# A change to a kernel

A Trainium2 kernel in raw Bass. Each change is traced through the code before it is run; then its result is given, and at the end why.

## The inputs

From the reference program:

~~~python
kernel_name = 'mk_decoder_postln_d1_seqx_r8_18f8ac'
~~~

The reference program's inputs, by name, type and shape:

~~~text
x: float32 [4, 256, 256]
ctx_1024: float32 [4, 256, 128]
L0_attn_wq: float32 [256, 256]
L0_attn_wk: float32 [256, 256]
L0_attn_wv: float32 [256, 256]
L0_attn_wo: float32 [256, 256]
L0_attn_rel_pos: float32 [127, 8]
L0_xattn_in_proj_w: float32 [256, 128]
L0_xattn_conv_w: float32 [256, 1, 4]
L0_xattn_conv_b: float32 [256]
L0_xattn_x_proj_w: float32 [40, 256]
L0_xattn_dt_proj_w: float32 [256, 8]
L0_xattn_dt_proj_b: float32 [256]
L0_xattn_A_log: float32 [256, 16]
L0_xattn_D: float32 [256]
L0_ffn_Wr: float32 [256, 4]
L0_ffn_br: float32 [4]
L0_ffn_Wg: float32 [4, 256, 1024]
L0_ffn_Wu: float32 [4, 256, 1024]
L0_ffn_Wd: float32 [4, 1024, 256]
~~~

## The kernel

This version passes the check below. Parts that the changes do not touch are left out, as marked.

~~~python
from contextlib import ExitStack
import concourse.bass as bass
from concourse import mybir
F32 = mybir.dt.float32
BF16 = mybir.dt.bfloat16
F16 = mybir.dt.float16
I32 = mybir.dt.int32
U32 = mybir.dt.uint32
ALU = mybir.AluOpType
ACT = mybir.ActivationFunctionType
AX = mybir.AxisListType
P = 128
BATCH, SEQ, DM = 4, 256, 256
TOK = BATCH * SEQ
TT = TOK // P
KT = DM // P
HEADS, DH = 32, 8
HALF = 512
DC = 128
STATES, TAPS, RANK = 16, 4, 8
# ... lines 21 to 24 left out
QUADS = HEADS // 4
VW = DH + 1
SPREAD = 2 * SEQ - 1
EXPERTS, DFF = 4, 1024
FT = DFF // P
SLOTS = TT + EXPERTS - 1
EPS = 1e-5
# ... lines 32 to 38 stand in the diff
    with ExitStack() as stack:
        def sb(name, shape, dt=F32):
            return stack.enter_context(nc.sbuf_tensor(name, shape, dt))
        def sem(name):
            return stack.enter_context(nc.semaphore(name))
        def dram(name, shape, dt):
            return nc.dram_tensor(name, shape, dt, kind="Internal").ap()
# ... lines 46 to 52 stand in the diff
        woT = sb("woT", [P, KT, DM])
        vaug = sb("vaug", [P, TT, HEADS, VW])
# ... lines 55 to 57 left out
        yT = sb("yT", [P, KT, TOK])
        wr_s = sb("wr_s", [P, KT, EXPERTS])
        br_s = sb("br_s", [P, EXPERTS])
        stats = sb("stats", [P, TT, 6])
        mv = sb("mv", [P, TT, 2])
        rstd = sb("rstd", [P, TT])
        nwt = sb("nwt", [P, TT])
        veps = sb("veps", [P, TT])
        ARENA = 41 * 1024
        arena = sb("arena", [P, ARENA])
        top = [0]
        def carve(cols, *shape, dt=F32, rows=P):
            a = arena[0:rows, top[0]:top[0] + cols]
            top[0] += cols
            assert top[0] <= ARENA, top[0]
            if dt != F32:
                a = a.bitcast(dt)
            if len(shape) == 2:
                a = a.rearrange("p (a b) -> p a b", a=shape[0])
            if len(shape) == 3:
                a = a.rearrange("p (a b c) -> p a b c", a=shape[0], b=shape[1])
            return a
        stacks = [carve(HEADS // 2 * SEQ // 2, HEADS // 2, SEQ, dt=BF16) for _ in range(4)]
        qst, kst = stacks[0::2], stacks[1::2]
        stacks_top = top[0]
        prob = [carve(4 * SEQ) for _ in range(4)]
        ctxS = [carve(QUADS * SEQ, QUADS, SEQ) for _ in range(2)]
        ctxn = carve(DM)
        ctxnT = carve(KT * P, KT, P)
        negm = [carve(2 * HEADS, 2, HEADS) for _ in range(2)]
# ... lines 88 to 93 stand in the diff
        wg_s = carve(EXPERTS * KT * DFF)
# ... lines 95 to 101 stand in the diff
        dtu = carve(KT * TOK, KT, TOK)
        bc3 = carve(TOK, 2, TOK, dt=BF16, rows=96)
        sel = carve(STATES * P // 2, STATES, P, dt=BF16, rows=96)
# ... lines 105 to 113 stand in the diff
        ctxT = carve(TOK)
        top[0] = stacks_top
# ... lines 116 to 129 left out
        assert top[0] <= weights_at - 256
        top[0] = weights_at
# ... lines 132 to 138 stand in the diff
        top[0] = weights_at
        spt = carve(KT * TOK, KT, TOK)
        top[0] = dtu_at
        wT = carve(3 * KT * DM, 3 * KT, DM)
        inw = carve(KT * DC, KT, DC)
        inwT = carve(DM)
        assert top[0] <= dtu_at + KT * TOK
# ... lines 146 to 158 stand in the diff
        gate_w = carve(TT)
        oh = carve(TT * EXPERTS, TT, EXPERTS)
# ... lines 161 to 165 left out
        thr = carve(TT)
# ... lines 167 to 170 left out
        ones32 = carve(32)
        pos = carve(TT)
        slot_no = carve(SLOTS)
        e_cmp = carve(SLOTS)
        e_of = carve(SLOTS)
        e_int = carve(SLOTS, dt=I32)
# ... lines 177 to 197 stand in the diff
        ld_w = sem("ld_w")
        ld_misc = sem("ld_misc")
        consts = sem("consts")
# ... lines 201 to 204 left out
        u_ready = sem("u_ready")
        split_ready = sem("split_ready")
# ... lines 207 to 218 stand in the diff
        dve_mark = sem("dve_mark")
# ... lines 220 to 226 stand in the diff
        diag_out = sem("diag_out")
        hank_in = sem("hank_in")
# ... lines 229 to 236 left out
        b_scores = sem("b_scores")
        p_ready = sem("p_ready")
        pv_done = sem("pv_done")
        pv_out = sem("pv_out")
        tail_pe = sem("tail_pe")
        tail_dve = sem("tail_dve")
# ... lines 243 to 265 stand in the diff
        ge_ready = sem("ge_ready")
        h_ready = sem("h_ready")
# ... lines 268 to 295 left out
        def _(sp):
# ... lines 297 to 335 left out
            def send_max(b):
                sp.wait_ge(m_ready, b + 1)
                for hh in range(2):
                    sp.dma_start(qst[b % 2][64 * hh + ROWS:64 * hh + ROWS + 1, :, :],
                                 negmT[16 * hh:16 * hh + 16, :]).then_inc(m_in, 16)
            for b in range(2):
                sp.wait_ge(ones_rows, b + 1)
# ... lines 343 to 345 left out
            sp.wait_ge(scan_in, 1)
            sp.wait_ge(split_ready, BATCH)
            def load_gate_up(dst, src, e):
# ... lines 349 to 372 stand in the diff
            g = nc.gpsimd
            order = [0]
            def link(ins):
                order[0] += 1
                ins.then_inc(pool_order, 1)
                pool.wait_ge(pool_order, order[0])
            link(g.memset(identf[:, :], 0.0))
            g.affine_select(out=identf[:, :], in_=identf[:, :], compare_op=ALU.not_equal, fill=1.0, base=0,
                            pattern=[[-1, P]], channel_multiplier=1).then_inc(consts, 1)
# ... lines 382 to 385 left out
            g.affine_select(out=flip[:, :], in_=flip[:, :], compare_op=ALU.not_equal, fill=1.0, base=-(P - 1),
                            pattern=[[1, P]], channel_multiplier=1)
            link(g.memset(sel, 0.0))
            for k in range(3):
                link(g.affine_select(out=sel, in_=sel, compare_op=ALU.not_equal, fill=1.0, base=-32 * k,
                                     pattern=[[-1, STATES], [0, P]], channel_multiplier=1))
            g.memset(vaug[:, :, :, DH:VW], 1.0)
            link(g.memset(rows_s[:, :, :], 0.0))
            for buf in range(2):
                if buf:
                    pool.wait_ge(pe_fill, F_Q)
                for lo in (32, 96):
                    ins = g.memset(kst[buf][lo:lo + 32, :, :], 1.0)
                    link(ins)
# ... lines 400 to 405 stand in the diff
                    wait_evac(pool, F_C + b // 2)
                link(g.tensor_copy(bc3[:, :, cols], bcf[:, :, cols]))
                link(g.tensor_tensor(bcf[:, :, cols], bcf[:, :, cols], bc3[:, :, cols], ALU.subtract))
                link(g.tensor_copy(bc3[32:64, :, cols], bcf[32:64, :, cols]))
                link(g.tensor_copy(bc3[64:96, :, cols], bcf[64:96, :, cols]))
                link(g.tensor_tensor(bc3[64:96, :, cols], bcf[64:96, :, cols], bc3[64:96, :, cols], ALU.subtract))
# ... lines 412 to 447 stand in the diff
            def begin(j):
                if j >= 8:
                    wait_evac(pe, j - 8)
                return j % 8
            pe.wait_ge(consts, 1)
# ... lines 453 to 523 left out
            project_u(F_C, xpC, 96)
            wait_evac(pe, FILLS - 1)
# ... lines 526 to 532 stand in the diff
                    last = mm(ps[:, 4 + m % 2, i * SEQ:(i + 1) * SEQ], sel[:, n, :],
                              bc3[:, i, b * SEQ:(b + 1) * SEQ], start=True, stop=True)
                last.then_inc(bc_ready, 1)
            pe.wait_ge(hank_ready, 1)
            def scores_a(b, pair, qt, n):
                bank = n % 2
                hh, h0 = pair // 8, 2 * pair % 16
# ... lines 540 to 577 left out
            def misc_begin():
                if misc[0]:
                    pe.wait_ge(tail_dve, misc[0])
                misc[0] += 1
            def turn_max(b):
                pe.wait_ge(a_max, 32 * (b + 1))
                misc_begin()
                for qt in range(KT):
                    last = nc.tensor.transpose(ps[0:HEADS, 7, qt * P:(qt + 1) * P], negm[b % 2][:, qt, :],
                                               identf[:, :])
                last.then_inc(tail_pe, 1)
            def tail(b, step):
                qt, k = step // 4, step % 4
                if k < 2:
                    pe.wait_ge(pv_out, QUADS * (b + 1) + 1)
                misc_begin()
                if k < 2:
                    for i in range(4):
                        last = nc.tensor.transpose(ps[:, 7, i * P:(i + 1) * P],
                                                   ctxS[b % 2][:, 4 * k + i, qt * P:(qt + 1) * P], identf[:, :])
                elif k == 2:
                    for i in range(KT):
                        last = nc.tensor.transpose(ps[:, 7, i * P:(i + 1) * P], ctxn[:, i * P:(i + 1) * P],
                                                   identf[:, :])
                else:
                    for i in range(KT):
# ... lines 604 to 609 stand in the diff
                    scores_a(*unit)
            turn_max(0)
            spread(0)
            for b in range(BATCH):
                pe.wait_ge(m_in, 32 * (b + 1))
                for qd in range(QUADS):
                    if qd in (0, 4) and b + 1 < BATCH:
                        pe.wait_ge(stack_in[(b + 1) % 2][qd // 4], 16 * 12 * ((b + 1) // 2 + 1))
                    for i in range(4):
# ... lines 619 to 622 left out
                            scores_a(*unit)
# ... lines 624 to 658 stand in the diff
            mm(ps[:, 5, 0:EXPERTS * TT], ltri, oh_cols, start=True, stop=True)
            mm(ps[:, 6, 0:EXPERTS * TT], ones_b, oh_cols, start=True, stop=True).then_inc(count_pe, 1)
# ... lines 661 to 680 stand in the diff
                            last = mm(ps[:, b0 + fh, :], xcur[:, k, :],
                                      w[:, bass.ds((e * KT + k) * DFF + fh * HALF, HALF)], start=(k == 0), stop=(k == KT - 1))
                last.then_inc(gu_done, 1)
            def turn_h(s):
                pe.wait_ge(h_ready, s + 1)
                for f in range(FT):
                    last = nc.tensor.transpose(ps[:, 4 + f // 4, (f % 4) * P:(f % 4 + 1) * P],
                                               hcur[:, f * P:(f + 1) * P], identf[:, :])
                last.then_inc(ht_pe, 1)
            def down(s, e):
                pe.wait_ge(ht_ready, s + 1)
                pe.wait_ge(z_ready, s + 1)
                for f in range(FT):
                    last = mm(ps[:, 6, 0:DM], hT[:, f, :], wd_s[:, bass.ds((e * FT + f) * DM, DM)], start=(f == 0),
                              stop=(f == FT - 1))
# ... lines 696 to 707 stand in the diff
            A = nc.scalar.activation
# ... lines 709 to 711 left out
            for j in range(2):
                bank = filled(F_CTX + j)
                A(ctxT[:, j * HALF:(j + 1) * HALF], ps[:, bank, :], ACT.Copy).then_inc(act_evac, 1)
            bank = filled(F_DTW)
            A(dtwT, ps[0:RANK, bank, 0:DM], ACT.Copy).then_inc(act_evac, 1)
            act.wait_ge(consts, 2)
# ... lines 718 to 756 left out
            for j in range(4):
                bank = filled(F_V + j)
                A(vaug[:, 2 * j:2 * j + 2, :, 0:DH].rearrange("p t h d -> p (t h) d"),
                  ps[:, bank, :].rearrange("p (h d) -> p h d", d=DH), ACT.Copy).then_inc(act_evac, 1)
            for i, f in enumerate((F_B, F_C)):
                for hf in range(2):
                    bank = filled(f + hf)
                    A(bcf[:, i, hf * HALF:(hf + 1) * HALF], ps[0:96, bank, :], ACT.Copy).then_inc(act_evac, 1)
            def decay(m):
                b, n = m // STATES, m % STATES
                act.wait_ge(scanned, m + 1 if m >= 4 else 4)
                for k in range(KT):
                    A(dA[m % 4][:, k, 1:SEQ], dts[:, k, b * SEQ + 1:(b + 1) * SEQ], ACT.Exp,
                      scale=acol[:, k, n:n + 1]).then_inc(da_ready, 1)
# ... lines 771 to 776 stand in the diff
                if slot >= 2:
                    act.wait_ge(pv_done, slot - 1)
                A(prob[2 * (slot % 2) + kt][:, pr * HALF:(pr + 1) * HALF], ps[:, 2 + n % 2, :],
# ... lines 780 to 817 stand in the diff
            put_hT(SLOTS - 1)
        @block.vector
        def _(dve):
            v = nc.vector
            order = [0]
            def link(ins):
                order[0] += 1
                ins.then_inc(dve_order, 1)
                dve.wait_ge(dve_order, order[0])
            R = RANK + 2 * STATES
            dve.wait_ge(consts, 2)
# ... lines 829 to 888 left out
            dve.sem_inc(pv_out, 1)
            dve.sem_inc(scan_in, 1)
            def inject(m):
                b = m // STATES
                dve.wait_ge(bc_ready, m + 1)
                v.tensor_tensor(dBu[m % 2], dtu[:, :, b * SEQ:(b + 1) * SEQ],
                                ps[:, 4 + m % 2, 0:SEQ].rearrange("p (o l) -> p o l", o=1)
                                .broadcast_to([P, KT, SEQ]), ALU.mult).then_inc(dbu_ready, 1)
            def scan(m):
                flat = "p k l -> p (k l)"
                dve.wait_ge(dbu_ready, m + 1)
                dve.wait_ge(da_ready, 2 * m + 2)
# ... lines 901 to 922 stand in the diff
                dve.wait_ge(tail_pe, misc[0])
            def put_max(b):
                misc_filled()
                if b:
                    dve.wait_ge(m_in, 32 * b)
                link(v.tensor_scalar_mul(negmT, ps[0:HEADS, 7, 0:SEQ], -1.0))
                dve.sem_inc(m_ready, 1)
                dve.sem_inc(tail_dve, 1)
            def tail(b, step):
                qt, k = step // 4, step % 4
                misc_filled()
                if k < 2:
                    quad = ps[:, 7, :].rearrange("p (h c) -> p h c", c=32)
                    link(v.reciprocal(rcp.rearrange("p (h o) -> p h o", o=1), quad[:, :, DH:VW]))
                    v.tensor_tensor(ctxn[:, k * P:(k + 1) * P].rearrange("p (h d) -> p h d", d=DH),
                                    quad[:, :, 0:DH],
                                    rcp.rearrange("p (h o) -> p h o", o=1).broadcast_to([P, 16, DH]),
                                    ALU.mult).then_inc(tail_dve, 1)
                elif k == 2:
                    v.tensor_copy(ctxnT.rearrange("p k t -> p (k t)"), ps[:, 7, 0:DM]).then_inc(tail_dve, 1)
                else:
                    t = 2 * b + qt
                    v.tensor_tensor(xres[:, t, :], xres[:, t, :], ps[:, 7, 0:DM], ALU.add).then_inc(tail_dve, 1)
# ... lines 946 to 951 stand in the diff
            put_max(0)
            for b in range(BATCH):
                for qd in range(QUADS):
                    for i in range(4):
# ... lines 956 to 958 left out
                        for unit in quarter(a_units(b + 1, qd), i):
# ... lines 960 to 1021 stand in the diff
            link(v.tensor_tensor(lg, lg, lmax3, ALU.subtract))
# ... lines 1023 to 1026 left out
                link(v.tensor_tensor(run, run, oh[:, :, e], ALU.max))
            dve.sem_inc(oh_ready, 1)
# ... lines 1029 to 1036 stand in the diff
            link(v.tensor_copy(total.rearrange("p e t -> p (e t)"), ps[:, 6, 0:EXPERTS * TT]))
            for e in range(EXPERTS):
# ... lines 1039 to 1053 left out
            for t in range(TT):
                v.tensor_scalar(onehot[t], iota16, pos[:, t:t + 1], None, ALU.is_equal).then_inc(hot_ready, 1)
            link(v.tensor_scalar(e_of, slot_no, tile0[:, 1:2], None, ALU.is_ge))
            for e in range(2, EXPERTS):
                link(v.scalar_tensor_tensor(out=e_of, in0=slot_no, scalar=tile0[:, e:e + 1], in1=e_of,
# ... lines 1059 to 1072 stand in the diff
                    ins.then_inc(row_order, 1)
# ... lines 1074 to 1080 stand in the diff
                step(v.bn_aggr(mv[:, 0, :], stats[:, 0, :]))
                dve.sem_inc(z_ready, 1)
# ... lines 1083 to 1089 left out
                v.tensor_scalar(row, zrow, mv[:, 0, 0:1], rs, ALU.subtract, ALU.mult).then_inc(row_ready, 1)
            dve.sem_inc(row_ready, 1)
# ... lines 1092 to 1117 left out
~~~

## The check

Each version is built for the chip and then run in the instruction-level simulator with its race detector on. The run must end, and the outputs must be finite and agree with the reference within bounds. A version can fail by a data race, a semaphore race, a deadlock, NaN or inf, wrong values, a read of memory that it has not written, or a refusal by the build. The simulator fills memory that was never written with NaN and refuses most reads of bytes that still belong to an earlier tile.

## Change 1, to the kernel above

~~~diff
--- before.py
+++ after.py
@@ -32,7 +32,6 @@
 LOG1P = [1.0, -0.499998927, 0.333297104, -0.249516159, 0.196632743, -0.152696669, 0.105436236, -0.0563736148,
          0.0195425283, -0.00317605701]
 RSQRT_SEED = 0x5F3759DF
-XW = DM + 4
 FAR = 2048
 def decoder_layer(nc, x, ctx_in, wq, wk, wv, wo, rel_pos, in_proj_w, conv_w, conv_b, x_proj_w, dt_proj_w,
                   dt_proj_b, A_log, D, Wr, br, Wg, Wu, Wd, out):
@@ -46,7 +45,7 @@
         diag_d = dram("diag_d", (1, SPREAD), F32)
         qp_d = [dram(f"qp{i}_d", (DM, TOK), BF16) for i in range(3)]
         kp_d = [dram(f"kp{i}_d", (DM, TOK), BF16) for i in range(3)]
-        x2_d = dram("x2_d", (TOK, XW), F32)
+        x2_d = dram("x2_d", (TOK, DM), F32)
         xres = sb("xres", [P, TT, DM])
         identf = sb("identf", [P, P])
         flip = sb("flip", [P, P], F16)
@@ -88,6 +87,7 @@
         negmT = carve(SEQ // 2, dt=BF16, rows=HEADS)
         rcp = carve(16)
         acol = carve(KT * STATES, KT, STATES)
+        lg = carve(TT * EXPERTS, TT, EXPERTS)
         weights_at = stacks_top + 4096 + 4096 + 1024
         assert top[0] <= weights_at
         top[0] = weights_at
@@ -95,7 +95,7 @@
         wu_s = carve(EXPERTS * KT * DFF)
         wd_s = carve(EXPERTS * FT * DM)
         weights_end = top[0]
-        late_at = weights_at + EXPERTS * KT * DFF + 2 * KT * DFF
+        late_at = weights_at + (EXPERTS + 1) * KT * DFF
         top[0] = late_at
         dts = carve(KT * TOK, KT, TOK)
         dtu_at = top[0]
@@ -105,9 +105,14 @@
         tiles_at = top[0]
         dA = [carve(HALF, KT, SEQ) for _ in range(4)]
         dBu = [carve(HALF, KT, SEQ) for _ in range(2)]
-        hst = [carve(HALF, KT, SEQ) for _ in range(2)]
-        prod = [carve(HALF, KT, SEQ) for _ in range(4)]
-        assert top[0] <= weights_end
+        hst = [carve(HALF, KT, SEQ) for _ in range(4)]
+        crow = [carve(SEQ) for _ in range(2)]
+        gate_at = weights_end - 3 * KT * SEQ
+        assert top[0] <= gate_at and gate_at >= weights_end - FT * DM
+        top[0] = gate_at
+        sg = carve(KT * SEQ, KT, SEQ)
+        gated = carve(KT * SEQ, KT, SEQ)
+        x2T = carve(KT * SEQ, KT, SEQ)
         top[0] = stacks_top // 2
         w_raw = carve(4 * KT * DM, 4 * KT, DM)
         ctx_tok = carve(TT * DC, TT, DC)
@@ -132,7 +137,6 @@
         xin = carve(KT * BATCH * PB, KT, BATCH, PB)
         u = carve(KT * TOK, KT, TOK)
         ta = carve(KT * TOK, KT, TOK)
-        tb = carve(KT * TOK, KT, TOK)
         bcf = carve(2 * TOK, 2, TOK, rows=96)
         dtlow = carve(TOK, rows=RANK)
         assert top[0] <= late_at
@@ -146,13 +150,9 @@
         top[0] = tiles_at
         rest = [carve(KT * TOK, KT, TOK) for _ in range(2)]
         xT = carve(KT * TOK, KT, TOK)
+        tb = carve(KT * TOK, KT, TOK)
         assert top[0] <= weights_end
         top[0] = 0
-        sg = carve(TT * DM, TT, DM)
-        gated = carve(TT * DM, TT, DM)
-        x2T = carve(KT * TOK, KT, TOK)
-        x2 = carve(TT * XW, TT, XW)
-        lg = carve(TT * EXPERTS, TT, EXPERTS)
         ex = carve(TT * EXPERTS, TT, EXPERTS)
         lmax = carve(TT)
         lsum = carve(TT)
@@ -177,21 +177,20 @@
         idx = carve(SLOTS, dt=U32)
         ltri = carve(P // 2, dt=BF16)
         ones_b = carve(P // 2, dt=BF16)
-        tokid = carve(TT, dt=F16)[:, 0:TT]
+        tokg = carve(2 * TT * 2, TT, 4, dt=F16)
+        gslot = carve(SLOTS)
         iota16 = carve(SLOTS * P // 2, dt=F16)
-        assert top[0] <= weights_at, (top[0], weights_at)
-        top[0] = 0
+        assert top[0] <= stacks_top // 2
+        top[0] = stacks_top // 2
         onehot = [carve(SLOTS * P // 2, dt=F16) for _ in range(TT)]
-        assert top[0] <= 3 * TT * DM
-        rows_s = sb("rows_s", [P, SLOTS, XW])
-        top[0] = 0
-        xsT = carve(KT * SLOTS * P, KT, SLOTS * P)
+        xrow = carve(DM)
         xcur = carve(KT * P, KT, P)
         ge = carve(DFF)
         hcur = carve(DFF)
         hT = carve(FT * P, FT, P)
         zrow = carve(DM)
         assert top[0] <= weights_at
+        rows_s = sb("rows_s", [P, SLOTS, DM])
         ps = stack.enter_context(nc.psum_tensor("ps", [P, 8, HALF], F32))
         ld_ctx = sem("ld_ctx")
         ld_x = sem("ld_x")
@@ -207,12 +206,13 @@
         dbu_ready = sem("dbu_ready")
         row_order = sem("row_order")
         sp_exp = sem("sp_exp")
+        c_ready = sem("c_ready")
+        hc_ready = sem("hc_ready")
         a_exp = sem("a_exp")
         scan_in = sem("scan_in")
         bc_ready = sem("bc_ready")
         da_ready = sem("da_ready")
         scanned = sem("scanned")
-        prod_ready = sem("prod_ready")
         y_added = sem("y_added")
         pe_mark = sem("pe_mark")
         act_mark = sem("act_mark")
@@ -220,7 +220,6 @@
         dve_order = sem("dve_order")
         act_order = sem("act_order")
         pool_order = sem("pool_order")
-        mixer_done = sem("mixer_done")
         part_ready = [[sem(f"part_ready{n}{i}") for i in range(3)] for n in range(2)]
         part_out = [sem(f"part_out{i}") for i in range(3)]
         diag_ready = sem("diag_ready")
@@ -243,23 +242,19 @@
         x1_ready = sem("x1_ready")
         sg_ready = sem("sg_ready")
         gated_ready = sem("gated_ready")
-        back_pe = sem("back_pe")
         x2_ready = sem("x2_ready")
-        x2t_pe = sem("x2t_pe")
-        x2t_out = sem("x2t_out")
-        logit_pe = sem("logit_pe")
         logit_dve = sem("logit_dve")
         gate_exp = sem("gate_exp")
         oh_ready = sem("oh_ready")
         count_pe = sem("count_pe")
         hot_ready = sem("hot_ready")
         idx_pe = sem("idx_pe")
-        x2_full = sem("x2_full")
         x2_out = sem("x2_out")
         idx_ready = sem("idx_ready")
         rows_in = [sem(f"rows_in{s}") for s in range(SLOTS)]
-        xs_pe = sem("xs_pe")
-        xs_out = sem("xs_out")
+        xrow_ready = sem("xrow_ready")
+        xt_pe = sem("xt_pe")
+        last_wd = sem("last_wd")
         w_in = sem("w_in")
         xcur_ready = sem("xcur_ready")
         gu_done = sem("gu_done")
@@ -349,24 +344,33 @@
                 for k in range(KT):
                     sp.dma_start(dst[:, (e * KT + k) * DFF:(e * KT + k + 1) * DFF],
                                  src[e, k * P:(k + 1) * P, :]).then_inc(w_in, 16)
-            early = [(wg_s, Wg, e) for e in range(EXPERTS)] + [(wu_s, Wu, e) for e in range(2)]
+            early = [(wg_s, Wg, e) for e in range(EXPERTS)] + [(wu_s, Wu, 0)]
+            def load_down(e):
+                sp.dma_start(wd_s[:, e * FT * DM:(e + 1) * FT * DM].rearrange("p (k f) -> p k f", k=FT),
+                             Wd[e].rearrange("(k p) f -> p k f", p=P)).then_inc(w_in, 16)
+            def store_x2(b):
+                sp.wait_ge(x2_ready, b + 1)
+                sp.dma_start(x2_d.rearrange("(t p) c -> p t c", p=P)[:, 2 * b:2 * b + 2, :],
+                             xres[:, 2 * b:2 * b + 2, :]).then_inc(x2_out, 16)
             for b in range(BATCH):
                 for hh in range(2):
+                    if hh == 1 and b + 1 < BATCH:
+                        send_max(b + 1)
                     if b + 2 < BATCH:
                         sp.wait_ge(b_scores, 4 * (QUADS * b + 4 * (hh + 1)))
                         load_stack(b + 2, hh)
                     if early:
                         load_gate_up(*early.pop(0))
-                if b + 1 < BATCH:
-                    send_max(b + 1)
+                if b:
+                    store_x2(b - 1)
             sp.wait_ge(y_added, STATES * BATCH)
-            for e in range(2, EXPERTS):
+            for e in range(1, EXPERTS):
                 load_gate_up(wu_s, Wu, e)
-            for e in range(EXPERTS):
-                sp.dma_start(wd_s[:, e * FT * DM:(e + 1) * FT * DM].rearrange("p (k f) -> p k f", k=FT),
-                             Wd[e].rearrange("(k p) f -> p k f", p=P)).then_inc(w_in, 16)
-            sp.wait_ge(x2_full, 1)
-            sp.dma_start(x2_d.rearrange("(t p) c -> p t c", p=P), x2).then_inc(x2_out, 16)
+            for e in range(EXPERTS - 1):
+                load_down(e)
+            store_x2(BATCH - 1)
+            sp.wait_ge(oh_ready, 1)
+            load_down(EXPERTS - 1)
             sp.wait_ge(out_done, 16 * SLOTS)
         @block.gpsimd
         def _(pool):
@@ -400,6 +404,21 @@
                 pool.sem_inc(ones_rows, 1)
                 if buf == 0:
                     pool.sem_inc(consts, 1)
+            def routing_constants():
+                pool.wait_ge(b_scores, 4 * 3 * QUADS)
+                link(g.iota(thr, pattern=[[P, TT]], base=0, channel_multiplier=0,
+                            allow_small_or_imprecise_dtypes=True))
+                link(g.iota(slot_no, pattern=[[1, SLOTS]], base=0, channel_multiplier=0,
+                            allow_small_or_imprecise_dtypes=True))
+                link(g.iota(iota16, pattern=[[1, SLOTS * P]], base=0, channel_multiplier=0,
+                            allow_small_or_imprecise_dtypes=True))
+                link(g.iota(tokg[:, :, 0], pattern=[[P, TT]], base=-FAR, channel_multiplier=1,
+                            allow_small_or_imprecise_dtypes=True))
+                link(g.memset(ones32, 1.0))
+                link(g.memset(ones_b, 1.0))
+                link(g.memset(ltri, 1.0))
+                g.affine_select(out=ltri, in_=ltri, compare_op=ALU.is_gt, fill=0.0, base=0,
+                                pattern=[[1, P]], channel_multiplier=-1).then_inc(consts, 1)
             for b in range(BATCH):
                 cols = slice(b * SEQ, (b + 1) * SEQ)
                 if b % 2 == 0:
@@ -412,36 +431,49 @@
                 pool.sem_inc(split_ready, 1)
             for m in range(STATES * BATCH):
                 b = m // STATES
-                pool.wait_ge(prod_ready, m + 1)
+                if m == 3 * STATES + 8:
+                    routing_constants()
+                h = hst[m % 4]
+                pool.wait_ge(scanned, m + 5)
+                pool.wait_ge(c_ready, m + 1)
+                g.tensor_tensor(h, h, crow[m % 2].rearrange("p (o l) -> p o l", o=1).broadcast_to([P, KT, SEQ]),
+                                ALU.mult).then_inc(hc_ready, 1)
+                pool.wait_ge(hc_ready, m + 1)
                 y = yT[:, :, b * SEQ:(b + 1) * SEQ]
                 if m:
                     pool.wait_ge(y_added, m)
-                g.tensor_tensor(y, y, prod[m % 4], ALU.add).then_inc(y_added, 1)
-            pool.wait_ge(x1_ready, 1)
-            g.iota(thr, pattern=[[P, TT]], base=0, channel_multiplier=0, allow_small_or_imprecise_dtypes=True)
-            g.iota(slot_no, pattern=[[1, SLOTS]], base=0, channel_multiplier=0,
-                   allow_small_or_imprecise_dtypes=True)
-            g.iota(iota16, pattern=[[1, SLOTS * P]], base=0, channel_multiplier=0,
-                   allow_small_or_imprecise_dtypes=True)
-            g.iota(tokid, pattern=[[P, TT]], base=-FAR, channel_multiplier=1,
-                   allow_small_or_imprecise_dtypes=True)
-            g.memset(ones32, 1.0)
-            g.memset(ones_b, 1.0)
-            link(g.memset(ltri, 1.0))
-            g.affine_select(out=ltri, in_=ltri, compare_op=ALU.is_gt, fill=0.0, base=0,
-                            pattern=[[1, P]], channel_multiplier=-1).then_inc(consts, 1)
-            pool.wait_ge(x2_out, 16)
-            pool.wait_ge(idx_ready, 1)
-            for s in range(SLOTS):
+                g.tensor_tensor(y, y, h, ALU.add).then_inc(y_added, 1)
+            def gather(s):
                 g.indirect_dma_start(out=rows_s[:, s, :], out_offset=None, in_=x2_d,
                                      in_offset=bass.IndirectOffsetOnAxis(ap=idx[:, s:s + 1], axis=0),
                                      bounds_check=TOK - 1, oob_is_err=False).then_inc(rows_in[s], 16)
-            for s in range(SLOTS):
+            def hand_row(s):
+                pool.wait_ge(rows_in[s], 16)
+                if s:
+                    pool.wait_ge(xt_pe, s)
+                g.tensor_copy(xrow, rows_s[:, s, :]).then_inc(xrow_ready, 1)
+            def scatter(s):
                 pool.wait_ge(row_ready, s + 2)
                 g.indirect_dma_start(out=out.rearrange("b s d -> (b s) d"),
                                      out_offset=bass.IndirectOffsetOnAxis(ap=idx[:, s:s + 1], axis=0),
-                                     in_=rows_s[:, s, 0:DM], in_offset=None,
+                                     in_=rows_s[:, s, :], in_offset=None,
                                      bounds_check=TOK - 1, oob_is_err=False).then_inc(out_done, 16)
+            pool.wait_ge(x2_out, 16 * BATCH)
+            pool.wait_ge(idx_ready, 1)
+            for s in range(3):
+                gather(s)
+            hand_row(0)
+            for s in range(3, 7):
+                gather(s)
+            hand_row(1)
+            for s in range(7, SLOTS):
+                gather(s)
+            for s in range(2, SLOTS):
+                hand_row(s)
+                if s >= 3:
+                    scatter(s - 3)
+            for s in range(SLOTS - 3, SLOTS):
+                scatter(s)
         @block.tensor
         def _(pe):
             mm = nc.tensor.matmul
@@ -526,7 +558,7 @@
             def spread(m):
                 b, n = m // STATES, m % STATES
                 if m >= 2:
-                    pe.wait_ge(prod_ready, m - 1)
+                    pe.wait_ge(c_ready, m - 1)
                 if n == 0:
                     pe.wait_ge(split_ready, b + 1)
                 for i in range(2):
@@ -604,6 +636,29 @@
                         last = mm(ps[:, 7, 0:DM], ctxnT[:, i, :], woT[:, i, :], start=(i == 0),
                                   stop=(i == KT - 1))
                 last.then_inc(tail_pe, 1)
+            def turn_back(b):
+                pe.wait_ge(gated_ready, b + 1)
+                misc_begin()
+                for i in range(4):
+                    lt, k = i // 2, i % 2
+                    last = nc.tensor.transpose(ps[:, 7, i * P:(i + 1) * P], gated[:, k, lt * P:(lt + 1) * P],
+                                               identf[:, :])
+                last.then_inc(tail_pe, 1)
+            def turn_x2(b):
+                pe.wait_ge(x2_ready, b + 1)
+                misc_begin()
+                for i in range(4):
+                    k, lt = i // 2, i % 2
+                    last = nc.tensor.transpose(ps[:, 7, i * P:(i + 1) * P], xres[:, 2 * b + lt, k * P:(k + 1) * P],
+                                               identf[:, :])
+                last.then_inc(tail_pe, 1)
+            def route(b):
+                misc_begin()
+                for lt in range(2):
+                    for k in range(KT):
+                        last = mm(ps[:, 7, lt * EXPERTS:(lt + 1) * EXPERTS], x2T[:, k, lt * P:(lt + 1) * P],
+                                  wr_s[:, k, :], start=(k == 0), stop=(k == KT - 1))
+                last.then_inc(tail_pe, 1)
             for hh in range(2):
                 pe.wait_ge(stack_in[0][hh], 16 * 12)
                 for unit in [u_ for qd in range(QUADS) for u_ in a_units(0, qd) if u_[1] // 8 == hh]:
@@ -624,35 +679,22 @@
                         scores_b(b, qd, i // 2, i % 2)
                         if i == 1 and (b or qd):
                             weigh(b - (qd == 0), (qd - 1) % QUADS)
-                    if qd == 7 and b + 1 < BATCH:
-                        turn_max(b + 1)
-                    if b and qd >= 1:
-                        for step in ([qd - 1] if qd < 7 else [6, 7]):
-                            tail(b - 1, step)
+                        if b and 1 <= qd <= 4 and i % 2 == 1:
+                            tail(b - 1, 2 * (qd - 1) + i // 2)
+                        if b and (qd, i) == (5, 3):
+                            turn_back(b - 1)
+                        if b and (qd, i) == (6, 3):
+                            turn_x2(b - 1)
+                        if b + 1 < BATCH and (qd, i) == (7, 1):
+                            turn_max(b + 1)
+                        if b and (qd, i) == (7, 3):
+                            route(b - 1)
             weigh(BATCH - 1, QUADS - 1)
             for step in range(8):
                 tail(BATCH - 1, step)
-            pe.wait_ge(gated_ready, 1)
-            for j in range(4):
-                for i in range(4):
-                    t, k = 2 * j + i // 2, i % 2
-                    b, lt = t // 2, t % 2
-                    last = nc.tensor.transpose(ps[:, j, i * P:(i + 1) * P],
-                                               gated[:, k * BATCH + b, lt * P:(lt + 1) * P], identf[:, :])
-                last.then_inc(back_pe, 1)
-            pe.wait_ge(x2_ready, 1)
-            for j in range(4):
-                for i in range(4):
-                    t = 4 * (j % 2) + i
-                    last = nc.tensor.transpose(ps[:, j, i * P:(i + 1) * P],
-                                               x2[:, t, (j // 2) * P:(j // 2 + 1) * P], identf[:, :])
-                last.then_inc(x2t_pe, 1)
-            pe.wait_ge(x2t_out, 4)
-            for t in range(TT):
-                for k in range(KT):
-                    last = mm(ps[:, 4, t * EXPERTS:(t + 1) * EXPERTS], x2T[:, k, t * P:(t + 1) * P], wr_s[:, k, :],
-                              start=(k == 0), stop=(k == KT - 1))
-            last.then_inc(logit_pe, 1)
+            turn_back(BATCH - 1)
+            turn_x2(BATCH - 1)
+            route(BATCH - 1)
             pe.wait_ge(oh_ready, 1)
             pe.wait_ge(consts, 4)
             oh_cols = ohb.rearrange("p e t -> p (e t)")
@@ -661,20 +703,18 @@
             pe.wait_ge(hot_ready, TT)
             for s in range(SLOTS):
                 for t in range(TT):
-                    last = mm(ps[:, 7, s:s + 1], onehot[t][:, s * P:(s + 1) * P], tokid[:, t:t + 1],
+                    last = mm(ps[:, 7, 4 * s:4 * s + 3], onehot[t][:, s * P:(s + 1) * P], tokg[:, t, 0:3],
                               start=(t == 0), stop=(t == TT - 1))
             last.then_inc(idx_pe, 1)
-            for j in range(2 * ((SLOTS + 3) // 4)):
-                k, s0 = j % 2, 4 * (j // 2)
-                for i in range(min(4, SLOTS - s0)):
-                    pe.wait_ge(rows_in[s0 + i], 16)
-                    last = nc.tensor.transpose(ps[:, j, i * P:(i + 1) * P],
-                                               rows_s[:, s0 + i, k * P:(k + 1) * P], identf[:, :])
-                last.then_inc(xs_pe, 1)
-            pe.wait_ge(xs_out, 6)
-            pe.wait_ge(w_in, 16 * 20)
+            def turn_x(s):
+                pe.wait_ge(xrow_ready, s + 1)
+                pe.wait_ge(xcur_ready, s + 1)
+                for k in range(KT):
+                    last = nc.tensor.transpose(ps[:, 7, k * P:(k + 1) * P], xrow[:, k * P:(k + 1) * P],
+                                               identf[:, :])
+                last.then_inc(xt_pe, 1)
             def gate_up(s, e):
-                pe.wait_ge(xcur_ready, s + 1)
+                pe.wait_ge(xcur_ready, s + 2)
                 for w, b0 in ((wg_s, 0), (wu_s, 2)):
                     for fh in range(2):
                         for k in range(KT):
@@ -696,12 +736,20 @@
                 last.then_inc(y_done, 1)
             def expert_of(s):
                 return pe.value_load(e_int[0:1, bass.ds(s, 1)], min_val=0, max_val=EXPERTS - 1)
+            pe.wait_ge(idx_ready, 1)
+            turn_x(0)
+            pe.wait_ge(w_in, 16 * 20)
             gate_up(0, expert_of(0))
+            turn_x(1)
             turn_h(0)
-            with pe.Fori(1, SLOTS) as s:
+            with pe.Fori(1, SLOTS - 1) as s:
                 gate_up(s, expert_of(s))
+                turn_x(s + 1)
                 down(s - 1, expert_of(s - 1))
                 turn_h(s)
+            gate_up(SLOTS - 1, expert_of(SLOTS - 1))
+            down(SLOTS - 2, expert_of(SLOTS - 2))
+            turn_h(SLOTS - 1)
             down(SLOTS - 1, expert_of(SLOTS - 1))
         @block.scalar
         def _(act):
@@ -771,6 +819,19 @@
             act.wait_ge(scan_in, 1)
             decay(0)
             decay(1)
+            def take_c(m):
+                act.wait_ge(dbu_ready, m + 1)
+                if m >= 2:
+                    act.wait_ge(hc_ready, m - 1)
+                A(crow[m % 2], ps[:, 4 + m % 2, SEQ:2 * SEQ], ACT.Copy).then_inc(c_ready, 1)
+            def copy_context(n):
+                act.wait_ge(pv_done, n + 1)
+                if n >= 2 * QUADS and n % QUADS == 0:
+                    act.wait_ge(x1_ready, n // QUADS - 1)
+                A(ctxS[n // QUADS % 2][:, n % QUADS, :], ps[:, 6, 0:SEQ], ACT.Copy).then_inc(pv_out, 1)
+            def squash(b):
+                act.wait_ge(x1_ready, b + 1)
+                A(sg, xres[:, 2 * b:2 * b + 2, :], ACT.Tanh, scale=0.5).then_inc(sg_ready, 1)
             for n in range(4 * QUADS * BATCH):
                 slot, kt, pr = n // 4, n // 2 % 2, n % 2
                 act.wait_ge(b_scores, n + 1)
@@ -780,38 +841,35 @@
                   ACT.Exp).then_inc(p_ready, 1)
                 if n % 2 == 0 and n // 2 + 2 < STATES * BATCH:
                     decay(n // 2 + 2)
-            act.wait_ge(x1_ready, 1)
-            A(sg, xres[:, :, :], ACT.Silu).then_inc(sg_ready, 1)
-            for j in range(4):
-                act.wait_ge(x2t_pe, j + 1)
-                A(x2T[:, j // 2, (j % 2) * HALF:(j % 2 + 1) * HALF], ps[:, j, :], ACT.Copy).then_inc(x2t_out, 1)
+                if n % 2 == 1:
+                    take_c(n // 2)
+                if n % 4 == 1 and slot:
+                    copy_context(slot - 1)
+                if slot // QUADS and slot % QUADS == 5 and n % 4 == 0:
+                    squash(slot // QUADS - 1)
+            copy_context(QUADS * BATCH - 1)
+            squash(BATCH - 1)
             act.wait_ge(logit_dve, 1)
             A(ex, lg, ACT.Exp).then_inc(gate_exp, 1)
-            for j in range(2 * ((SLOTS + 3) // 4)):
-                k, s0 = j % 2, 4 * (j // 2)
-                w = min(4, SLOTS - s0) * P
-                act.wait_ge(xs_pe, j + 1)
-                A(xsT[:, k, s0 * P:s0 * P + w], ps[:, j, 0:w], ACT.Copy).then_inc(xs_out, 1)
-            act.wait_ge(xs_out, 6)
             def take_x(s):
-                A(xcur, xsT[:, :, bass.ds(s * P, P)], ACT.Copy).then_inc(xcur_ready, 1)
+                act.wait_ge(xt_pe, s + 1)
+                act.wait_ge(gu_done, s + 1)
+                A(xcur.rearrange("p k t -> p (k t)"), ps[:, 7, 0:DM], ACT.Copy).then_inc(xcur_ready, 1)
             def silu_gate(s):
-                act.wait_ge(gu_done, s + 1)
+                act.wait_ge(gu_done, s + 2)
                 A(ge, ps[:, 0:2, :].rearrange("p b c -> p (b c)"), ACT.Silu).then_inc(ge_ready, 1)
             def put_hT(s):
                 act.wait_ge(ht_pe, s + 1)
                 A(hT.rearrange("p f t -> p (f t)"), ps[:, 4:6, :].rearrange("p b c -> p (b c)"),
                   ACT.Copy).then_inc(ht_ready, 1)
+            act.sem_inc(xcur_ready, 1)
+            act.sem_inc(gu_done, 1)
             take_x(0)
             silu_gate(0)
-            act.wait_ge(gu_done, 1)
-            act.sem_inc(act_mark, 1)
             take_x(1)
             put_hT(0)
             with act.Fori(1, SLOTS - 1) as s:
                 silu_gate(s)
-                act.wait_ge(gu_done, s + 1)
-                act.sem_inc(act_mark, 1)
                 take_x(s + 1)
                 put_hT(s)
             silu_gate(SLOTS - 1)
@@ -901,22 +959,11 @@
                 v.tensor_tensor_scan(out=hst[m % 2].rearrange(flat), data0=dA[m % 4].rearrange(flat),
                                      data1=dBu[m % 2].rearrange(flat), initial=0.0, op0=ALU.mult,
                                      op1=ALU.add).then_inc(scanned, 1)
-            def read_out(m):
-                dve.wait_ge(scanned, m + 5)
-                if m >= 4:
-                    dve.wait_ge(y_added, m - 3)
-                v.tensor_tensor(prod[m % 4], hst[m % 2],
-                                ps[:, 4 + m % 2, SEQ:2 * SEQ].rearrange("p (o l) -> p o l", o=1)
-                                .broadcast_to([P, KT, SEQ]), ALU.mult).then_inc(prod_ready, 1)
             def maxima(b, pair, qt, n):
                 dve.wait_ge(a_scores, n + 1)
                 v.tensor_reduce(negm[b % 2][:, qt, 2 * pair:2 * pair + 2],
                                 ps[:, n % 2, :].rearrange("p (h k) -> p h k", h=2), axis=AX.X,
                                 op=ALU.max).then_inc(a_max, 1)
-            def copy_context(b, qd):
-                n = QUADS * b + qd
-                dve.wait_ge(pv_done, n + 1)
-                v.tensor_copy(ctxS[b % 2][:, qd, :], ps[:, 6, 0:SEQ]).then_inc(pv_out, 1)
             misc = [0]
             def misc_filled():
                 misc[0] += 1
@@ -946,6 +993,51 @@
                     dve.wait_ge(tail_dve, misc[0])
                     link(v.bn_stats(stats[:, t, :], xres[:, t, :]))
                     link(v.bn_aggr(mv[:, t, :], stats[:, t, :]))
+            def normalise(b):
+                two = slice(2 * b, 2 * b + 2)
+                vb, rb, wb = veps[:, two], rstd[:, two], nwt[:, two]
+                link(v.tensor_scalar_add(vb, mv[:, two, 1], EPS))
+                link(v.tensor_scalar(rb.bitcast(I32), vb.bitcast(I32), 1, None, ALU.logical_shift_right))
+                link(v.tensor_scalar(rb.bitcast(I32), rb.bitcast(I32), -1.0, float(RSQRT_SEED), ALU.mult, ALU.add))
+                link(v.tensor_scalar_mul(vb, vb, -0.5))
+                for _ in range(3):
+                    link(v.tensor_tensor(wb, rb, rb, ALU.mult))
+                    link(v.tensor_tensor(wb, wb, vb, ALU.mult))
+                    link(v.scalar_tensor_tensor(out=rb, in0=wb, scalar=1.5, in1=rb, op0=ALU.add, op1=ALU.mult))
+                for t in (2 * b, 2 * b + 1):
+                    ins = v.tensor_scalar(xres[:, t, :], xres[:, t, :], mv[:, t, 0:1], rstd[:, t:t + 1],
+                                          ALU.subtract, ALU.mult)
+                link(ins)
+            def finish_x1(b):
+                normalise(b)
+                dve.sem_inc(x1_ready, 1)
+            def gate(b):
+                dve.wait_ge(sg_ready, b + 1)
+                dve.wait_ge(y_added, STATES * (b + 1))
+                link(v.scalar_tensor_tensor(out=sg, in0=sg, scalar=1.0, in1=xres[:, 2 * b:2 * b + 2, :], op0=ALU.add,
+                                            op1=ALU.mult))
+                v.scalar_tensor_tensor(out=gated, in0=sg, scalar=0.5, in1=yT[:, :, b * SEQ:(b + 1) * SEQ],
+                                       op0=ALU.mult, op1=ALU.mult).then_inc(gated_ready, 1)
+            def finish_x2(b):
+                misc_filled()
+                both = xres[:, 2 * b:2 * b + 2, :].rearrange("p t d -> p (t d)")
+                link(v.tensor_tensor(both, both, ps[:, 7, :], ALU.add))
+                dve.sem_inc(tail_dve, 1)
+                for t in (2 * b, 2 * b + 1):
+                    link(v.bn_stats(stats[:, t, :], xres[:, t, :]))
+                for t in (2 * b, 2 * b + 1):
+                    link(v.bn_aggr(mv[:, t, :], stats[:, t, :]))
+                normalise(b)
+                dve.sem_inc(x2_ready, 1)
+            def put_x2(b):
+                misc_filled()
+                v.tensor_copy(x2T.rearrange("p k t -> p (k t)"), ps[:, 7, :]).then_inc(tail_dve, 1)
+            def put_logits(b):
+                misc_filled()
+                v.tensor_tensor(lg[:, 2 * b:2 * b + 2, :],
+                                ps[:, 7, 0:2 * EXPERTS].rearrange("p (t e) -> p t e", e=EXPERTS),
+                                br_s[:, :].rearrange("p (o e) -> p o e", o=1).broadcast_to([P, 2, EXPERTS]),
+                                ALU.add).then_inc(tail_dve, 1)
             for qd in range(QUADS):
                 for unit in a_units(0, qd):
                     maxima(*unit)
@@ -960,62 +1052,28 @@
                             maxima(*unit)
                         if i % 2 == 0:
                             scan(m)
-                        else:
-                            read_out(m)
-                        if i == 1 and (b or qd):
-                            copy_context(b - (qd == 0), (qd - 1) % QUADS)
-                    if qd == 7 and b + 1 < BATCH:
-                        put_max(b + 1)
-                    if b and qd >= 1:
-                        for step in ([qd - 1] if qd < 7 else [6, 7]):
-                            tail(b - 1, step)
-            copy_context(BATCH - 1, QUADS - 1)
+                        if b and 1 <= qd <= 4 and i % 2 == 1:
+                            tail(b - 1, 2 * (qd - 1) + i // 2)
+                        if b and (qd, i) == (4, 3):
+                            finish_x1(b - 1)
+                        if b and (qd, i) == (5, 1):
+                            gate(b - 1)
+                        if b and (qd, i) == (6, 0):
+                            finish_x2(b - 1)
+                        if b and (qd, i) == (7, 0):
+                            put_x2(b - 1)
+                        if b + 1 < BATCH and (qd, i) == (7, 1):
+                            put_max(b + 1)
+                        if b and (qd, i) == (7, 3):
+                            put_logits(b - 1)
             for step in range(8):
                 tail(BATCH - 1, step)
-            def inverse_root():
-                link(v.tensor_scalar_add(veps[:, :], mv[:, :, 1], EPS))
-                link(v.tensor_scalar(rstd[:, :].bitcast(I32), veps[:, :].bitcast(I32), 1, None,
-                                     ALU.logical_shift_right))
-                link(v.tensor_scalar(rstd[:, :].bitcast(I32), rstd[:, :].bitcast(I32), -1.0, float(RSQRT_SEED),
-                                     ALU.mult, ALU.add))
-                link(v.tensor_scalar_mul(veps[:, :], veps[:, :], -0.5))
-                for _ in range(3):
-                    link(v.tensor_tensor(nwt[:, :], rstd[:, :], rstd[:, :], ALU.mult))
-                    link(v.tensor_tensor(nwt[:, :], nwt[:, :], veps[:, :], ALU.mult))
-                    link(v.scalar_tensor_tensor(out=rstd[:, :], in0=nwt[:, :], scalar=1.5, in1=rstd[:, :],
-                                                op0=ALU.add, op1=ALU.mult))
-            def normalise(dst):
-                inverse_root()
-                for t in range(TT):
-                    link(v.tensor_scalar(dst(t), xres[:, t, :], mv[:, t, 0:1], rstd[:, t:t + 1], ALU.subtract,
-                                         ALU.mult))
-            normalise(lambda t: xres[:, t, :])
-            dve.sem_inc(x1_ready, 1)
-            dve.wait_ge(sg_ready, 1)
-            dve.wait_ge(y_added, STATES * BATCH)
-            for k in range(KT):
-                ins = v.tensor_tensor(gated[:, k * BATCH:(k + 1) * BATCH, :],
-                                      sg.rearrange("p (b k) l -> p k b l", k=KT)[:, k],
-                                      yT[:, k, :].rearrange("p (b l) -> p b l", b=BATCH), ALU.mult)
-                link(ins)
-            dve.sem_inc(gated_ready, 1)
-            for j in range(4):
-                dve.wait_ge(back_pe, j + 1)
-                link(v.tensor_tensor(xres[:, 2 * j:2 * j + 2, :].rearrange("p t d -> p (t d)"),
-                                     xres[:, 2 * j:2 * j + 2, :].rearrange("p t d -> p (t d)"), ps[:, j, :],
-                                     ALU.add))
-                for t in (2 * j, 2 * j + 1):
-                    v.bn_stats(stats[:, t, :], xres[:, t, :])
-                link(v.memset(nwt[:, 0:1], 0.0))
-                for t in (2 * j, 2 * j + 1):
-                    link(v.bn_aggr(mv[:, t, :], stats[:, t, :]))
-            link(v.memset(x2, 0.0))
-            normalise(lambda t: x2[:, t, 0:DM])
-            dve.sem_inc(x2_ready, 1)
-            dve.wait_ge(logit_pe, 1)
-            link(v.tensor_tensor(lg, ps[:, 4, 0:TT * EXPERTS].rearrange("p (t e) -> p t e", e=EXPERTS),
-                                 br_s[:, :].rearrange("p (o e) -> p o e", o=1).broadcast_to([P, TT, EXPERTS]),
-                                 ALU.add))
+            finish_x1(BATCH - 1)
+            gate(BATCH - 1)
+            finish_x2(BATCH - 1)
+            put_x2(BATCH - 1)
+            put_logits(BATCH - 1)
+            dve.wait_ge(tail_dve, misc[0])
             link(v.tensor_reduce(lmax, lg, axis=AX.X, op=ALU.max))
             lmax3 = lmax.rearrange("p (t o) -> p t o", o=1).broadcast_to([P, TT, EXPERTS])
             link(v.tensor_tensor(oh, lg, lmax3, ALU.is_ge))
@@ -1029,8 +1087,8 @@
             dve.wait_ge(gate_exp, 1)
             link(v.tensor_reduce(lsum, ex, axis=AX.X, op=ALU.add))
             link(v.reciprocal(gate_w, lsum))
-            link(v.tensor_copy(x2[:, :, DM:DM + 1], gate_w.rearrange("p (t o) -> p t o", o=1)))
-            dve.sem_inc(x2_full, 1)
+            link(v.tensor_copy(tokg[:, :, 1], gate_w))
+            link(v.tensor_tensor(tokg[:, :, 2], gate_w, tokg[:, :, 1], ALU.subtract))
             dve.wait_ge(count_pe, 1)
             dve.wait_ge(consts, 4)
             v.tensor_copy(within.rearrange("p e t -> p (e t)"), ps[:, 5, 0:EXPERTS * TT])
@@ -1059,14 +1117,16 @@
                                             op0=ALU.is_ge, op1=ALU.add))
             link(v.tensor_copy(e_int, e_of))
             dve.wait_ge(idx_pe, 1)
-            link(v.tensor_scalar_add(idx, ps[:, 7, 0:SLOTS], float(FAR)))
+            found = ps[:, 7, 0:4 * SLOTS].rearrange("p (s c) -> p s c", c=4)
+            link(v.tensor_scalar_add(idx, found[:, :, 0], float(FAR)))
+            link(v.tensor_copy(gslot, found[:, :, 1]))
+            link(v.tensor_tensor(gslot, gslot, found[:, :, 2], ALU.add))
             dve.sem_inc(idx_ready, 1)
             def make_h(s):
                 dve.wait_ge(ge_ready, s + 1)
                 v.tensor_tensor(hcur, ge, ps[:, 2:4, :].rearrange("p b c -> p (b c)"), ALU.mult).then_inc(h_ready, 1)
             def finish_rows(s):
-                row = rows_s[:, bass.ds(s, 1), 0:DM].rearrange("p o d -> p (o d)")
-                gate = rows_s[:, bass.ds(s, 1), DM:DM + 1].rearrange("p o d -> p (o d)")
+                row = rows_s[:, bass.ds(s, 1), :].rearrange("p o d -> p (o d)")
                 at = [ROW_STEPS * s]
                 def step(ins):
                     at[0] = at[0] + 1
@@ -1074,7 +1134,7 @@
                     dve.wait_ge(row_order, at[0])
                 dve.wait_ge(row_ready, s + 1)
                 dve.wait_ge(y_done, s + 1)
-                step(v.scalar_tensor_tensor(out=zrow, in0=ps[:, 6, 0:DM], scalar=gate, in1=row, op0=ALU.mult,
+                step(v.scalar_tensor_tensor(out=zrow, in0=ps[:, 6, 0:DM], scalar=gslot[:, bass.ds(s, 1)], in1=row, op0=ALU.mult,
                                             op1=ALU.add))
                 step(v.bn_stats(stats[:, 0, :], zrow))
                 dve.sem_inc(dve_mark, 1)
~~~

### Trace

1. The diff, hunk by hunk.
- `XW` goes; `x2_d` becomes (TOK, DM).
- `lg` moves below `weights_at`; `late_at` drops to five expert blocks.
- `hst` goes from 2 to 4 buffers, `prod` is removed, `crow` (2) is added; `sg`, `gated`, `x2T` become per-batch at `gate_at`; `tb` moves to the `rest`/`xT` overlay.
- `tokid` becomes `tokg`; `gslot`, `xrow` are added; `xsT` goes; `rows_s` has DM columns.
- Semaphores: `c_ready`, `hc_ready`, `xrow_ready`, `xt_pe` come; `prod_ready`, `back_pe`, `xs_*`, `x2_full` go.
- Sync queue: new order of loads, `send_max` and `store_x2`.
- Pool: multiplies `hst[m % 4]` by `crow` in place, then adds to `yT`; new row hand-over.
- TensorE: `spread` waits on `c_ready`; `turn_back`, `turn_x2`, `route` use bank 7; `turn_x` in the expert loop.
- ScalarE: `take_c`, `copy_context`, `squash`; `take_x` from bank 7.
- VectorE: `read_out` is gone; gate and normalise per batch; `gslot` as the gate.

2. Space. From `weights_at` = W, `late_at` = W+10240. `dts` ends at 12288, `dtu` at 14336, `bc3` at 15360, `sel` at 16384, which is `tiles_at`. `dA` takes 2048, `dBu` 1024, `hst` 2048, `crow` 512, so the top is 22016. `weights_end` is 24576 and `gate_at` is 23040, so `top[0] <= gate_at` holds, and `gate_at >= 22528` holds. `rest`, `xT`, `tb` take 8192 and end at exactly 24576. The asserts close.

3. Do the weight loads overwrite live tiles? The early `wu_s` block 0 ends at W+10240, which is `late_at`. The other loads follow `sp.wait_ge(y_added, STATES * BATCH)`. `load_down(2)` ends at 22528, below `gate_at`; expert 3 waits for `oh_ready`, after the last `put_logits`. Closed.

4. The scan hand-over. The writer, an unchanged context line, is `v.tensor_tensor_scan(out=hst[m % 2].rearrange(flat)`. The new reader and writer is Pool: `h = hst[m % 4]`, `pool.wait_ge(scanned, m + 5)`, `g.tensor_tensor(h, h, crow...)`. Is the index the same? m = 0: both 0. m = 1: both 1. m = 2: VectorE writes `hst[0]`, Pool uses `hst[2]`. m = 3: VectorE writes `hst[1]`, Pool uses `hst[3]`. m = 4: both 0. The indices disagree for half of all m.

5. What is in `hst[2]` at m = 2? It lies at `tiles_at` + 4096, where `xT` begins, and no printed line writes it under the name `hst`. Its bytes are thus leftovers of `xT`, or whatever the simulator makes of them, so y of odd pairs would be wrong. That is a wrong-value fault, met only when the result is compared, unless the run stops earlier.

6. Ordering of `hst[0]`: is scan(2) ordered with Pool's step 0? Previously `read_out(0)` sat on VectorE, before scan(2), and waited `scanned`; the reader is now on another engine. All of scan's waits are printed: `dve.wait_ge(dbu_ready, m + 1)` and `dve.wait_ge(da_ready, 2 * m + 2)`.
- `dbu_ready` 3 comes from inject(2) on VectorE, which waits `bc_ready` 3.
- `bc_ready` 3 comes from `spread(2)`, which waits `pe.wait_ge(c_ready, m - 1)`, that is 1.
- `c_ready` 1 comes from `take_c(0)`, which waits `dbu_ready` 1 and, since m < 2, nothing on `hc_ready`.
- `da_ready` 6 comes from `decay(2)`, which waits `scanned` 4.

No link comes from Pool's `hc_ready` or `y_added`. In the other direction Pool's step 0 waits only `scanned` 5, which scan(0) supplies (the initial count is 4), and `c_ready` 1. So scan(2) writing `hst[0]` and Pool's multiply of `hst[0]`, and its later add reading it, are unordered.

7. Could a left-out line order them? Lines 956 to 958 stand between the loop and the maxima, and are unseen. They were written for the older scheme, whose `y_added` wait for `prod` was in the removed `read_out`. The printed chain shows no edge, so the finding rests there. The Trainium skill's architecture page says engines synchronise only through semaphores and that unsynced access to the same memory is a real hazard.

8. Does the race persist later? m = 4: Pool's multiply 0 precedes scan(4) through `take_c(2)` waiting `hc_ready` 1, then `spread(4)` waiting `c_ready` 3. But scan(6) also writes `hst[0]`, while Pool's step 4 uses it: `spread(6)` waits `c_ready` 5, from `take_c(4)`, which waits `hc_ready` 3. Pool step 4 needs 5. So the pair is unordered again at m = 4 and 6, and at 60 and 62.

9. `crow` and the banks. `take_c(m)` waits `dbu_ready` m+1, so VectorE's read of bank 4 + m % 2 has ended; `spread(m)` waits for `c_ready` m-1. The overwrite of `crow[m % 2]` waits `hc_ready` m-1, after multiply m-2. Closed.

10. Bank 7 chain: each PE step calls `misc_begin`, and VectorE steps follow in the same order: tails at qd 1 to 4, `turn_back` (5,3) with `finish_x2` (6,0), `turn_x2` (6,3) with `put_x2` (7,0), `turn_max` with `put_max` (7,1), `route` with `put_logits` (7,3). The orders match.

11. Sync queue: `send_max(b + 1)` waits for `m_ready`, raised at (7,1) of b, before `load_stack(b + 2, 1)`, which is needed only later. `store_x2(0)` in b = 1 waits for `finish_x2(0)` in that batch. No cycle shows.

12. Expert loop: ACT primes `xcur_ready` and `gu_done` with 1. `turn_x(0)` passes at 1, `take_x(0)` gives 2, `gate_up(0)` waits 2, `turn_x(1)` waits 2. `gu_done` reaches 2 only from `gate_up(0)`, after `take_x(0)`. `w_in` counts 8 + 8 + 4 = 20. Closed.

13. `tokg`: 32 words give 64 fp16, rearranged with a = 8, so 8 columns; 0 to 2 are used and all three are written before `hot_ready`. PSUM columns up to 43 of bank 7 fit. `gslot` is an fp32 scalar. Closed.

14. Weighing. The wrong buffer for m % 4 in (2, 3) would spoil y, but the unordered pair scan(2) against Pool's step 0 on `hst[0]` is met during the run, on every schedule as an ordering gap, ahead of any comparison of outputs. The forecast is a data race on `hst`; wrong values from the index mismatch rank second.

Verdict before the run: it fails with a data race (chance of passing: 3 in 100).

### Result

The version failed with a data race.

~~~text
RaceCondition: Single-core race (core 0)
WRITE(arena) without proper synchronization with prior op READ(arena) which is Pool instruction #44, but this WRITE is only synchronized with Pool instructions through #27.
Prior Instruction I-330 :  PL TensorTensor wait:S[hc_ready]>=1 out=[dt.float32@yT_set:[[2048, 128], [1024, 2], [1, 256]]] in=[dt.float32@yT_set:[[2048, 128], [1024, 2], [1, 256]], dt.float32@arena_set+36864:[[41984, 128], [1, 512]]] op=AluOpType.add  update:S[y_added]++1
Current Instruction I-4993 : DVE TensorScalarPtr wait:S[da_ready]>=6 out=[dt.float32@arena_set+36864:[[41984, 128], [1, 512]]] in=[dt.float32@arena_set+34816:[[41984, 128], [1, 512]], 0, dt.float32@arena_set+35840:[[41984, 128], [1, 512]]] op0=AluOpType.mult reverse0=False op1=AluOpType.add reverse1=False apply_transpose=False is_tensor_scalar_addr=False is_scalar_tensor_tensor=True is_tensor_tensor_scan=True negate_second_output=False  update:S[scanned]++1
~~~

## Trying a fix

Steps 4 and 6 found it: I-4993, waiting `da_ready` 6, is scan(2) writing `hst[0]`, at 36864; I-330 is Pool's add 0 still reading it. The repair tried here is index `m % 4` plus a `y_added` wait, because a step's `hc_ready` increment does not cover that step's add.

~~~diff
--- before.py
+++ after.py
@@ -957,5 +957,7 @@
                 dve.wait_ge(dbu_ready, m + 1)
                 dve.wait_ge(da_ready, 2 * m + 2)
-                v.tensor_tensor_scan(out=hst[m % 2].rearrange(flat), data0=dA[m % 4].rearrange(flat),
+                if m >= 4:
+                    dve.wait_ge(y_added, m - 3)
+                v.tensor_tensor_scan(out=hst[m % 4].rearrange(flat), data0=dA[m % 4].rearrange(flat),
                                      data1=dBu[m % 2].rearrange(flat), initial=0.0, op0=ALU.mult,
                                      op1=ALU.add).then_inc(scanned, 1)
~~~

Scan(m) now fills the buffer that Pool step m uses, and `y_added` m-3 puts it after add m-4, the last reader of that buffer. The added wait closes no cycle: add m-4 needs `take_c(m-4)`, while scan(m) already depends on `take_c(m-2)`. Space is unchanged. The remaining risk is a fault hidden until now, above all `turn_max` at (7, 1), whose `a_max` count rests on left-out lines. Chance of passing: 84 in 100.

The patched version passed the check.

The run confirms that the index and the `y_added` wait together cure the fault; neither was tested alone, and the patched version was not run on a chip. The order is no more than reuse needs: scan(m) can no longer overlap the add of step m-4. The forecast's doubt about `turn_max` at (7, 1), which rested on left-out lines, did not come true. The check met no other fault.

## Why change 1 failed

The deciding rule, from the Trainium skill's architecture overview, is that engines synchronise only through semaphores. Before the change, `read_out` read `hst` on VectorE, its `prod_ready` increment was waited for by `spread` and so reached the scan two steps later through `bc_ready` and `dbu_ready`, and Pool saw only `prod`. A chip would give wrong values too: Pool reads a buffer that no scan fills for m % 4 of 2 or 3.

The trace in hindsight. The forecast was right, by the true cause. Step 6 decided it; step 4's index mismatch is why scan(2) and Pool's step 0 meet in `hst[0]`, and the missing wait for the add is a fault of its own. Step 8 puts only the multiply of step 0 before scan(4) and overlooks the add: add 0 reads `hst[0]` too. The result settles step 7's doubt: the left-out lines supply no ordering for this pair. Step 6's initial `scanned` count of 4 was inferred, since its line is left out. Step 5's wrong values were not observed, as the race stopped the run first; the patched version, with `hst[m % 4]` in the scan, has neither that fault nor step 8's later pairs.

To carry over. When a buffer's consumer moves to another engine or its ring changes size, check that the producer uses the same index and that each reuse is ordered, by a wait or a chain of waits, after the consumer's last use of that buffer.
